# GCN0 phase: block-wise score products on 32-column array tiles, with a regrouped buffer for the left and right projections

A Trainium2 kernel in raw Bass, reviewed for correctness before it was run.

## The reference

~~~python
import numpy as np
import jax
import jax.numpy as jnp
def _softmax(x, axis=-1):
    return jax.nn.softmax(x, axis=axis)
def _gelu(x):
    return jax.nn.gelu(x, approximate=True)
def _silu(x):
    return jax.nn.silu(x)
def _sigmoid(x):
    return jax.nn.sigmoid(x)
def _layernorm(x, axis=-1, eps=1e-05):
    m = jnp.mean(x, axis=axis, keepdims=True)
    v = jnp.var(x, axis=axis, keepdims=True)
    return (x - m) / jnp.sqrt(v + eps)
def _scatter_add(tgt, idx, src, axis=0):
    return tgt.at[idx].add(src)
def _segment_sum(src, seg, n):
    return jax.ops.segment_sum(src, seg, n)
kernel_name = 'mk_adj_preln_d4_adj_r2_151433'
def setup_inputs(seed: int=0):
    np.random.seed(seed)
    _w = jnp.asarray
    def _rec_inputs():
        import jax
        import jax.numpy as jnp
        _gk = jax.random.key(seed)
        x = -0.0004039 + 1 * jax.random.normal(jax.random.fold_in(_gk, 1), (128, 64, 384), jnp.float32)
        _w = (1.0 + jnp.arange(64, dtype=jnp.float32)) ** (-0.5)
        _w = _w / _w.mean()
        _pij = jnp.clip(0.125 * _w[:, None] * _w[None, :], 0.0, 1.0)
        _a = jax.random.uniform(jax.random.fold_in(_gk, 2), (128, 64, 64)) < _pij
        _af = _a.astype(jnp.float32)
        adj = _af
        return (x, adj)
    x, adj = _rec_inputs()
    def _L0_gnn_setup():
        import jax, jax.numpy as jnp
        import numpy as np
        B, S, H, L = (32, 256, 384, 2)
        def _layer_norm(z, a, b, eps=0.001):
            mu = jnp.mean(z, axis=-1, keepdims=True)
            sigma = jnp.std(z, axis=-1, keepdims=True, ddof=1)
            return (z - mu) / (sigma + eps) * a + b
        key = jax.random.key(seed)
        ks = jax.random.split(key, 6)
        hidden_state = jax.random.normal(ks[0], (B, S, H), dtype=jnp.float32)
        adjacency_matrix = (jax.random.uniform(ks[1], (B, S, S)) < 0.2).astype(jnp.float32)
        W_left = 0.05 * jax.random.normal(ks[2], (L, H, H), dtype=jnp.float32)
        W_right = 0.05 * jax.random.normal(ks[3], (L, H, H), dtype=jnp.float32)
        W_lin = 0.05 * jax.random.normal(ks[4], (L, H, H), dtype=jnp.float32)
        b_lin = jnp.zeros((L, H), dtype=jnp.float32)
        ln_a = jnp.ones((L, H), dtype=jnp.float32)
        ln_b = jnp.zeros((L, H), dtype=jnp.float32)
        return {'hidden_state': hidden_state, 'adjacency_matrix': adjacency_matrix, 'W_left': W_left, 'W_right': W_right, 'W_lin': W_lin, 'b_lin': b_lin, 'ln_a': ln_a, 'ln_b': ln_b}
    _L0_gnn_all = _L0_gnn_setup()
    _L0_gnn_in = {k: v for k, v in _L0_gnn_all.items() if k in ('W_left', 'W_right', 'W_lin', 'b_lin', 'ln_a', 'ln_b')}
    del _L0_gnn_all
    def _L1_gnn_setup():
        import jax, jax.numpy as jnp
        import numpy as np
        NUM_HEADS = 12
        HIDDEN = 384
        HEAD = HIDDEN // NUM_HEADS
        B, N = (16, 256)
        key = jax.random.key(seed)
        ks = jax.random.split(key, 9)
        s = 0.02
        return {'x': jax.random.normal(ks[0], (B, N, HIDDEN), jnp.float32), 'spatial_encoding': jax.random.normal(ks[1], (B, N, N), jnp.float32), 'edge_encoding': jax.random.normal(ks[2], (B, N, N), jnp.float32), 'Wq': jax.random.normal(ks[3], (HIDDEN, HIDDEN), jnp.float32) * s, 'Wk': jax.random.normal(ks[4], (HIDDEN, HIDDEN), jnp.float32) * s, 'Wv': jax.random.normal(ks[5], (HIDDEN, HIDDEN), jnp.float32) * s, 'bv': jax.random.normal(ks[6], (HIDDEN,), jnp.float32) * s, 'Wo': jax.random.normal(ks[7], (HIDDEN, HIDDEN), jnp.float32) * s, 'bo': jax.random.normal(ks[8], (HIDDEN,), jnp.float32) * s}
    _L1_gnn_all = _L1_gnn_setup()
    _L1_gnn_in = {k: v for k, v in _L1_gnn_all.items() if k in ('Wq', 'Wk', 'Wv', 'bv', 'Wo', 'bo')}
    del _L1_gnn_all
    def _L2_gnn_setup():
        import jax, jax.numpy as jnp
        import numpy as np
        NUM_HEADS = 12
        HIDDEN = 384
        HEAD = HIDDEN // NUM_HEADS
        SCALE = HIDDEN ** (-0.5)
        key = jax.random.key(seed)
        ks = jax.random.split(key, 8)
        B, N = (16, 256)
        std = HIDDEN ** (-0.5)
        return {'x': jax.random.normal(ks[0], (B, N, HIDDEN), dtype=jnp.float32), 'encoding_bias': jax.random.normal(ks[1], (B, N, N), dtype=jnp.float32), 'Wq': jax.random.normal(ks[2], (HIDDEN, HIDDEN), dtype=jnp.float32) * std, 'Wk': jax.random.normal(ks[3], (HIDDEN, HIDDEN), dtype=jnp.float32) * std, 'Wv': jax.random.normal(ks[4], (HIDDEN, HIDDEN), dtype=jnp.float32) * std, 'bv': jax.random.normal(ks[5], (HIDDEN,), dtype=jnp.float32) * 0.01, 'Wo': jax.random.normal(ks[6], (HIDDEN, HIDDEN), dtype=jnp.float32) * std, 'bo': jax.random.normal(ks[7], (HIDDEN,), dtype=jnp.float32) * 0.01}
    _L2_gnn_all = _L2_gnn_setup()
    _L2_gnn_in = {k: v for k, v in _L2_gnn_all.items() if k in ('Wq', 'Wk', 'Wv', 'bv', 'Wo', 'bo')}
    del _L2_gnn_all
    def _L3_gnn_setup():
        import jax, jax.numpy as jnp
        import numpy as np
        LN_EPS = 1e-12
        def _digcn_forward(hidden_state, adjacency_matrix, Wl, bl, Ws, bs, Wr, br, ln_w, ln_b):
            B, S, D = hidden_state.shape
            temper = jnp.asarray(D, jnp.float32) ** 0.5
            i = jnp.arange(S)
            upper = (i[None, :] > i[:, None]).astype(hidden_state.dtype)
            lower = (i[None, :] < i[:, None]).astype(hidden_state.dtype)
            def layer(h, params):
                wl, b_l, ws, b_s, wr, b_r, g, beta = params
                u = jnp.einsum('bid,bjd->bij', h, h) / temper
                a = jax.nn.softmax(u, axis=-1)
                delta = a * adjacency_matrix
                attn = delta / (jnp.sum(delta, axis=-1, keepdims=True) + 1e-10)
                hl = h @ wl.T + b_l
                hs = h @ ws.T + b_s
                hr = h @ wr.T + b_r
                diag_a = jnp.diagonal(attn, axis1=1, axis2=2)
                ctx = jnp.einsum('bij,bjd->bid', attn * upper, hl) + diag_a[..., None] * hs + jnp.einsum('bij,bjd->bid', attn * lower, hr)
                mean = ctx.mean(-1, keepdims=True)
                var = ctx.var(-1, keepdims=True)
                o = (ctx - mean) / jnp.sqrt(var + LN_EPS) * g + beta
                return (jax.nn.relu(o), None)
            out, _ = jax.lax.scan(layer, hidden_state, (Wl, bl, Ws, bs, Wr, br, ln_w, ln_b))
            return out
        key = jax.random.key(seed)
        ks = jax.random.split(key, 6)
        B, S, D, L = (8, 512, 384, 2)
        scale = (1.0 / D) ** 0.5
        hidden_state = jax.random.normal(ks[0], (B, S, D), jnp.float32)
        adjacency_matrix = (jax.random.uniform(ks[1], (B, S, S)) < 0.05).astype(jnp.float32)
        Wl = jax.random.normal(ks[2], (L, D, D), jnp.float32) * scale
        Ws = jax.random.normal(ks[3], (L, D, D), jnp.float32) * scale
        Wr = jax.random.normal(ks[4], (L, D, D), jnp.float32) * scale
        bl = jnp.zeros((L, D), jnp.float32)
        bs = jnp.zeros((L, D), jnp.float32)
        br = jnp.zeros((L, D), jnp.float32)
        ln_w = jnp.ones((L, D), jnp.float32)
        ln_b = jnp.zeros((L, D), jnp.float32)
        return dict(hidden_state=hidden_state, adjacency_matrix=adjacency_matrix, Wl=Wl, bl=bl, Ws=Ws, bs=bs, Wr=Wr, br=br, ln_w=ln_w, ln_b=ln_b)
    _L3_gnn_all = _L3_gnn_setup()
    _L3_gnn_in = {k: v for k, v in _L3_gnn_all.items() if k in ('Wl', 'bl', 'Ws', 'bs', 'Wr', 'br', 'ln_w', 'ln_b')}
    del _L3_gnn_all
    return {'x': x, 'adj': adj, 'L0_gnn_W_left': _L0_gnn_in['W_left'], 'L0_gnn_W_right': _L0_gnn_in['W_right'], 'L0_gnn_W_lin': _L0_gnn_in['W_lin'], 'L0_gnn_b_lin': _L0_gnn_in['b_lin'], 'L0_gnn_ln_a': _L0_gnn_in['ln_a'], 'L0_gnn_ln_b': _L0_gnn_in['ln_b'], 'L1_gnn_Wq': _L1_gnn_in['Wq'], 'L1_gnn_Wk': _L1_gnn_in['Wk'], 'L1_gnn_Wv': _L1_gnn_in['Wv'], 'L1_gnn_bv': _L1_gnn_in['bv'], 'L1_gnn_Wo': _L1_gnn_in['Wo'], 'L1_gnn_bo': _L1_gnn_in['bo'], 'L2_gnn_Wq': _L2_gnn_in['Wq'], 'L2_gnn_Wk': _L2_gnn_in['Wk'], 'L2_gnn_Wv': _L2_gnn_in['Wv'], 'L2_gnn_bv': _L2_gnn_in['bv'], 'L2_gnn_Wo': _L2_gnn_in['Wo'], 'L2_gnn_bo': _L2_gnn_in['bo'], 'L3_gnn_Wl': _L3_gnn_in['Wl'], 'L3_gnn_bl': _L3_gnn_in['bl'], 'L3_gnn_Ws': _L3_gnn_in['Ws'], 'L3_gnn_bs': _L3_gnn_in['bs'], 'L3_gnn_Wr': _L3_gnn_in['Wr'], 'L3_gnn_br': _L3_gnn_in['br'], 'L3_gnn_ln_w': _L3_gnn_in['ln_w'], 'L3_gnn_ln_b': _L3_gnn_in['ln_b']}
def reference(x, adj, L0_gnn_W_left, L0_gnn_W_right, L0_gnn_W_lin, L0_gnn_b_lin, L0_gnn_ln_a, L0_gnn_ln_b, L1_gnn_Wq, L1_gnn_Wk, L1_gnn_Wv, L1_gnn_bv, L1_gnn_Wo, L1_gnn_bo, L2_gnn_Wq, L2_gnn_Wk, L2_gnn_Wv, L2_gnn_bv, L2_gnn_Wo, L2_gnn_bo, L3_gnn_Wl, L3_gnn_bl, L3_gnn_Ws, L3_gnn_bs, L3_gnn_Wr, L3_gnn_br, L3_gnn_ln_w, L3_gnn_ln_b):
    import jax
    import jax.numpy as jnp
    def _L0_gnn_ref(hidden_state, adjacency_matrix, W_left, W_right, W_lin, b_lin, ln_a, ln_b):
        import jax, jax.numpy as jnp
        import numpy as np
        B, S, H, L = (32, 256, 384, 2)
        def _layer_norm(z, a, b, eps=0.001):
            mu = jnp.mean(z, axis=-1, keepdims=True)
            sigma = jnp.std(z, axis=-1, keepdims=True, ddof=1)
            return (z - mu) / (sigma + eps) * a + b
        temper = float(np.sqrt(H))
        adj = adjacency_matrix
        adj_tri = jnp.triu(adj, k=1)
        diag_mask = jnp.triu(adj, k=0) - adj_tri
        h = hidden_state
        for l in range(L):
            m_left = jnp.einsum('bsh,oh->bso', h, W_left[l])
            m_right = jnp.einsum('bsh,oh->bso', h, W_right[l])
            u_left = jnp.einsum('bih,bjh->bij', h, m_left) / temper
            u_right = jnp.einsum('bih,bjh->bij', h, m_right) / temper
            u = u_left * adj_tri + u_left * diag_mask + u_right * jnp.swapaxes(adj_tri, 1, 2)
            delta_exp_u = jnp.exp(u) * adj
            attention = delta_exp_u / (jnp.sum(delta_exp_u, axis=2, keepdims=True) + 1e-10)
            h_lin = jnp.einsum('bsh,oh->bso', h, W_lin[l]) + b_lin[l]
            ctx = jnp.matmul(attention, h_lin)
            h = jax.nn.relu(_layer_norm(ctx, ln_a[l], ln_b[l]))
        return h
    def _L1_gnn_ref(x, spatial_encoding, edge_encoding, Wq, Wk, Wv, bv, Wo, bo):
        import jax, jax.numpy as jnp
        import numpy as np
        NUM_HEADS = 12
        HIDDEN = 384
        HEAD = HIDDEN // NUM_HEADS
        B, N = (16, 256)
        b, n, h = x.shape
        scale = jnp.asarray(HIDDEN, x.dtype) ** (-0.5)
        q = (x @ Wq.T).reshape(b, n, NUM_HEADS, HEAD)
        k = (x @ Wk.T).reshape(b, n, NUM_HEADS, HEAD)
        v = (x @ Wv.T + bv).reshape(b, n, NUM_HEADS, HEAD)
        bias = (spatial_encoding + edge_encoding)[:, None]
        scores = jnp.einsum('bqhd,bkhd->bhqk', q, k) * scale + bias
        row_nonzero = jnp.any(scores != 0, axis=-1, keepdims=True)
        scores = jnp.where(row_nonzero, scores, -jnp.inf)
        p = jax.nn.softmax(scores, axis=-1)
        p = jnp.nan_to_num(p)
        out = jnp.einsum('bhqk,bkhd->bqhd', p, v).reshape(b, n, h)
        return out @ Wo.T + bo
    def _L2_gnn_ref(x, encoding_bias, Wq, Wk, Wv, bv, Wo, bo):
        import jax, jax.numpy as jnp
        import numpy as np
        NUM_HEADS = 12
        HIDDEN = 384
        HEAD = HIDDEN // NUM_HEADS
        SCALE = HIDDEN ** (-0.5)
        B, N, _ = x.shape
        q = (x @ Wq.T).reshape(B, N, NUM_HEADS, HEAD)
        k = (x @ Wk.T).reshape(B, N, NUM_HEADS, HEAD)
        v = (x @ Wv.T + bv).reshape(B, N, NUM_HEADS, HEAD)
        a = jnp.einsum('bnhd,bmhd->bhnm', q, k) * SCALE + encoding_bias[:, None, :, :]
        pad_mask = jnp.all(a == 0, axis=-1)
        a = jnp.where(pad_mask[..., None], -jnp.inf, a)
        a = jax.nn.softmax(a, axis=-1)
        a = jnp.nan_to_num(a)
        o = jnp.einsum('bhnm,bmhd->bnhd', a, v).reshape(B, N, HIDDEN)
        return o @ Wo.T + bo
    def _L3_gnn_ref(hidden_state, adjacency_matrix, Wl, bl, Ws, bs, Wr, br, ln_w, ln_b):
        import jax, jax.numpy as jnp
        import numpy as np
        LN_EPS = 1e-12
        def _digcn_forward(hidden_state, adjacency_matrix, Wl, bl, Ws, bs, Wr, br, ln_w, ln_b):
            B, S, D = hidden_state.shape
            temper = jnp.asarray(D, jnp.float32) ** 0.5
            i = jnp.arange(S)
            upper = (i[None, :] > i[:, None]).astype(hidden_state.dtype)
            lower = (i[None, :] < i[:, None]).astype(hidden_state.dtype)
            def layer(h, params):
                wl, b_l, ws, b_s, wr, b_r, g, beta = params
                u = jnp.einsum('bid,bjd->bij', h, h) / temper
                a = jax.nn.softmax(u, axis=-1)
                delta = a * adjacency_matrix
                attn = delta / (jnp.sum(delta, axis=-1, keepdims=True) + 1e-10)
                hl = h @ wl.T + b_l
                hs = h @ ws.T + b_s
                hr = h @ wr.T + b_r
                diag_a = jnp.diagonal(attn, axis1=1, axis2=2)
                ctx = jnp.einsum('bij,bjd->bid', attn * upper, hl) + diag_a[..., None] * hs + jnp.einsum('bij,bjd->bid', attn * lower, hr)
                mean = ctx.mean(-1, keepdims=True)
                var = ctx.var(-1, keepdims=True)
                o = (ctx - mean) / jnp.sqrt(var + LN_EPS) * g + beta
                return (jax.nn.relu(o), None)
            out, _ = jax.lax.scan(layer, hidden_state, (Wl, bl, Ws, bs, Wr, br, ln_w, ln_b))
            return out
        return _digcn_forward(hidden_state, adjacency_matrix, Wl, bl, Ws, bs, Wr, br, ln_w, ln_b)
    h = jnp.maximum(_layernorm(x, axis=-1), 0.0)
    x = x + _L0_gnn_ref(h, adj, L0_gnn_W_left, L0_gnn_W_right, L0_gnn_W_lin, L0_gnn_b_lin, L0_gnn_ln_a, L0_gnn_ln_b)
    h = jnp.maximum(_layernorm(x, axis=-1), 0.0)
    x = x + _L1_gnn_ref(h, adj, adj, L1_gnn_Wq, L1_gnn_Wk, L1_gnn_Wv, L1_gnn_bv, L1_gnn_Wo, L1_gnn_bo)
    h = jnp.maximum(_layernorm(x, axis=-1), 0.0)
    x = x + _L2_gnn_ref(h, adj, L2_gnn_Wq, L2_gnn_Wk, L2_gnn_Wv, L2_gnn_bv, L2_gnn_Wo, L2_gnn_bo)
    h = jnp.maximum(_layernorm(x, axis=-1), 0.0)
    x = x + _L3_gnn_ref(h, adj, L3_gnn_Wl, L3_gnn_bl, L3_gnn_Ws, L3_gnn_bs, L3_gnn_Wr, L3_gnn_br, L3_gnn_ln_w, L3_gnn_ln_b)
    return x
_drawn_inputs = setup_inputs
def setup_inputs(seed=0):
    import zlib
    import numpy as np
    out = dict(_drawn_inputs(seed))
    spreads = {'L0_gnn_b_lin': (0.0, 0.1),
     'L0_gnn_ln_a': (1.0, 0.2),
     'L0_gnn_ln_b': (0.0, 0.1),
     'L3_gnn_bl': (0.0, 0.1),
     'L3_gnn_bs': (0.0, 0.275),
     'L3_gnn_br': (0.0, 0.1),
     'L3_gnn_ln_w': (1.0, 0.2),
     'L3_gnn_ln_b': (0.0, 0.1)}
    factors = {'L0_gnn_W_right': 3.428,
     'L1_gnn_Wq': 28.985,
     'L1_gnn_Wk': 29.193,
     'L1_gnn_bv': 8.0,
     'L1_gnn_bo': 4.215,
     'L2_gnn_Wq': 8.0,
     'L2_gnn_Wk': 8.0,
     'L2_gnn_bv': 7.921,
     'L2_gnn_bo': 8.0}
    for name, (base, spread) in spreads.items():
        noise = np.random.default_rng([zlib.crc32(name.encode()), seed]).standard_normal(out[name].shape)
        drawn = base * np.exp(spread * noise) if base else spread * noise
        out[name] = jnp.asarray(drawn.astype(out[name].dtype))
    for name, factor in factors.items():
        out[name] = (out[name] * factor).astype(out[name].dtype)
    return out
~~~

## The kernel before

This version passed the check below.

Parts that the change does not touch are left out, as marked.

~~~python
from contextlib import ExitStack
import numpy as np
from concourse import mybir
GRAPHS, NODES, FEAT = 128, 64, 384
P = 128
C = FEAT // P
T = 2
TOK = T * P
STREAMS = 2
GROUPS = GRAPHS * NODES // TOK
ITER = GROUPS // STREAMS
HEADS = 12
HD = FEAT // HEADS
HT = HEADS * T
HPC = P // HD
BANK = 512
MATS = 6
STAGED = 4
EARLY = range(2)
LN_EPS = 1e-5
GCN0_ORDERS = [
    "aT_1.0' mr_1.1' hT_0.0 agg_1.0' u_1.1' lin_1.1' mr_0.0 aT_1.1' ml_0.0 hT_0.1 u_0.0 lin_0.0 aT_0.0 "
# ... lines 23 to 33 left out
PT_BANK = (0, 2, 3)
ATT_ORDERS = [
# ... lines 36 to 57 left out
ALU = mybir.AluOpType
ACT = mybir.ActivationFunctionType
F32 = mybir.dt.float32
F32R = mybir.dt.float32r
AX = mybir.AxisListType
# ... lines 63 to 91 left out
def wide(ps, bank):
    return ps[:, bank:bank + 2, :].rearrange("p a b -> p (a b)")[:, 0:C * TOK].rearrange("p (c t) -> p c t", c=C)
def take_waits(pe):
    pe.nop(nofuse=True)
def quarters():
    half = FEAT // 2
    return [(t, slice(k * half, (k + 1) * half)) for t in range(T) for k in range(2)]
def counts(order, stages):
    return [Count(order, s, stages) for s in range(STREAMS)]
# ... lines 101 to 113 left out
def exact_product(nc, out, terms):
    for k, (lhs_hi, lhs_lo, rhs_hi, rhs_lo) in enumerate(terms):
        nc.tensor.matmul(out, lhs_hi, rhs_hi, start=(k == 0), stop=False)
        nc.tensor.matmul(out, lhs_hi, rhs_lo, start=False, stop=False)
        last = nc.tensor.matmul(out, lhs_lo, rhs_hi, start=False, stop=(k == len(terms) - 1))
    return last
class Shared:
# ... lines 121 to 123 left out
def weight_split(nc, g, phase, mats, act, dve):
    if act is not None:
        for m in mats:
            weights_wait(act, g, phase, m)
            nc.scalar.activation(g.w_hi[:, m], g.w_raw[:, m], ACT.Copy).then_inc(g.hi_split[phase], 1)
    if dve is not None:
        for m in mats:
# ... lines 131 to 196 left out
def phase_sems(nc, g, ctx, phase):
    m = Sems()
    def sem(name):
        return ctx.enter_context(nc.semaphore(f"{name}_{phase}"))
# ... lines 201 to 209 left out
def gcn0_phase(nc, g, phase, x_out, b_lin, gain, beta, ln_cols):
    TEMPER = float(np.sqrt(FEAT))
    LEFT, RIGHT, LIN = range(3)
    UNBIASED = float(np.sqrt(FEAT / (FEAT - 1.0)))
    pe_order, act_order, dve_order, pool_order = engine_orders(GCN0_ORDERS)
    def both(stages_):
        return {f"{st}_{l}": [f"{name}_{l}" for name in names] for l in range(2) for st, names in stages_.items()}
    PE = counts(pe_order, both({n: [n] for n in ["hT", "ml", "mr", "lin", "u", "aT", "agg"]}))
    AC = counts(act_order, {"norm": ["h"], **both({"hT": ["hT"], "ml": ["ml"], "mr": ["mr"], "soft": ["e"],
                                                   "aT": ["aT"], "z": ["z"]})})
    DV = counts(dve_order, {"stat": ["stats", "aggr"], "gain": ["gain"], "beta": ["beta"], "out": ["xout"],
                            **both({"split": ["t_hi", "t_lo"], "lin": ["lin"], "soft": ["w", "u"],
                                    "att": ["ea"], "sum": ["asum", "asum_eps", "rasum"],
                                    "agg": ["lstats", "laggr"], "ln": ["lsig", "lrstd", "n"]})})
    PO = counts(pool_order, {"stat": ["eps", "rstd", "shift"], "adj_0": ["adj_0", "clr_0"],
                             "adj_1": ["adj_1", "clr_1"], "agg_0": ["lstd_0"], "agg_1": ["lstd_1"]})
    with ExitStack() as ctx:
        def sb(name, shape, dt=F32):
            return ctx.enter_context(nc.sbuf_tensor(f"{name}_{phase}", shape, dt))
        sems = phase_sems(nc, g, ctx, phase)
        pe_done, act_done, dve_done, pool_done = sems.pe_done, sems.act_done, sems.dve_done, sems.pool_done
        lin_row = [sb(f"lin_row{l}", [P, FEAT]) for l in range(2)]
        gain_row, beta_row = sb("gain_row", [P, FEAT]), sb("beta_row", [P, FEAT])
        cols = sb("ln_cols", [P, 2, C])
        rows = [(lin_row[0][:], b_lin[0]), (lin_row[1][:], b_lin[1]), (gain_row[:], gain[1]), (beta_row[:], beta[1])]
        params_count = 16 * (len(rows) + 1)
        bufs = []
        for s in range(STREAMS):
            b = Buf()
            b.xin, b.adjin = g.xin[s], g.adjin[s]
            b.x = sb(f"x{s}", [P, T, FEAT])
            b.adj = sb(f"adj{s}", [P, 2, T, NODES])
            b.clr = sb(f"clr{s}", [P, 2, T, 2, NODES])
            b.st = sb(f"st{s}", [P, T, 6])
            b.mv = sb(f"mv{s}", [P, T, 2])
            b.rstd = sb(f"rstd{s}", [P, T])
            b.x_st = sb(f"x_st{s}", [P, T, 6])
            b.x_mv = sb(f"x_mv{s}", [P, T, 2])
            b.x_rstd = sb(f"x_rstd{s}", [P, T])
            b.x_shift = sb(f"x_shift{s}", [P, T])
            b.h = sb(f"h{s}", [P, T, FEAT])
            b.t_hi = sb(f"t_hi{s}", [P, C, TOK], F32R)
            b.t_lo = sb(f"t_lo{s}", [P, C, TOK], F32R)
            b.hT = sb(f"hT{s}", [P, C, TOK])
            b.mlr = sb(f"mlr{s}", [P, C, 2, TOK])
            b.hw = sb(f"hw{s}", [P, T, FEAT])
            b.w = sb(f"w{s}", [P, T, 2, NODES])
            b.d = sb(f"d{s}", [P, T, NODES])
            b.ea = sb(f"ea{s}", [P, T, NODES])
            b.asum = sb(f"asum{s}", [P, T])
            b.rasum = sb(f"rasum{s}", [P, T])
            b.aT = sb(f"aT{s}", [P, P])
            b.z = [sb(f"z{l}_{s}", [P, T, FEAT]) for l in range(2)]
            b.xout = sb(f"xout{s}", [P, T, FEAT])
            b.ps = g.ps[s]
            b.rows = [wide(b.ps, 0), wide(b.ps, 2)]
            b.e = [b.ps[:, 3 - 2 * l, P:2 * P].rearrange("p (t k) -> p t k", t=T) for l in range(2)]
            bufs.append(b)
        block = ctx.enter_context(nc.Block())
        @block.sync
        def _(sp):
            def adj_free(s, i):
                sp.wait_ge(pool_done[s], PO[s].all(i, ("clr_0", 0), ("clr_1", 0)))
            def x_free(s, i):
                sp.wait_ge(act_done[s], AC[s]("h", i))
            def x_new(s, i):
                sp.wait_ge(dve_done[s], DV[s]("xout", i))
            def x_again(s, i):
                sp.dma_start(bufs[s].x[:], g.sources[phase][0][i * STREAMS + s]).then_inc(sems.x_again[s], 16)
            sp.dma_start(g.w_raw[:, :STAGED], g.weights[0][:, :STAGED]).then_inc(g.weights_in[0], 16)
            for dst, src in g.const_loads:
                sp.dma_start(dst, src).then_inc(g.const_in, 16)
            sp.dma_start(cols[:], ln_cols).then_inc(sems.params_in, 16)
            move_program(nc, sp, g, phase, 6, rows, x_out, bufs, sems, adj_free, x_free, x_new, x_again)
        @block.gpsimd
        def _(pool):
            nc.gpsimd.memset(g.neg_half[:], -0.5).then_inc(g.powers, 1)
            nc.gpsimd.memset(g.ones[:], 1.0).then_inc(g.powers, 1)
            nc.gpsimd.memset(g.pos_half[:], 0.5).then_inc(g.powers, 1)
            nc.gpsimd.memset(g.neg_one[:], -1.0).then_inc(g.powers, 1)
            nc.gpsimd.memset(g.log_tiny[:], float(np.log(1e-10))).then_inc(g.powers, 1)
            pool.wait_ge(g.powers, 5)
            pool.wait_ge(g.const_in, g.const_count)
            def stat(s, i):
                b = bufs[s]
                pool.wait_ge(dve_done[s], DV[s]("aggr", i))
# ... lines 296 to 318 left out
                def stage(s, i):
                    b = bufs[s]
                    pool.wait_ge(dve_done[s], DV[s](f"laggr_{l}", i))
                    nc.gpsimd.tensor_tensor(b.rstd[:], b.mv[:, :, 1], g.pos_half[:, 0:T],
                                            ALU.pow).then_inc(pool_done[s], 1)
                return stage
            run_stages(pool, pool_order, {"stat": stat, "adj_0": adj(0), "adj_1": adj(1),
                                          "agg_0": agg(0), "agg_1": agg(1)})
        @block.scalar
        def _(act):
            weight_split(nc, g, phase, EARLY, act, None)
            def norm(s, i):
                b = bufs[s]
                act.wait_ge(pool_done[s], PO[s]("shift", i))
                if later(i):
                    act.wait_ge(pe_done[s], PE[s]("hT_0", i - 1))
                for t in range(T):
                    ins = nc.scalar.activation(b.h[:, t], b.xin[:, t], ACT.Relu, bias=b.x_shift[:, t:t + 1],
                                               scale=b.x_rstd[:, t:t + 1])
                ins.then_inc(act_done[s], 1)
            def layer(l):
                def hT(s, i):
                    b = bufs[s]
                    if l == 0:
                        act.wait_ge(pe_done[s], PE[s].all(i, ("hT_0", 0), ("u_1", 1)))
                        if later(i):
                            act.wait_ge(dve_done[s], DV[s]("t_lo_1", i - 1))
                        nc.scalar.activation(b.hT[:], b.rows[0], ACT.Copy).then_inc(act_done[s], 1)
                        if first(s, i):
                            weight_split(nc, g, phase, range(len(EARLY), 6), act, None)
                            act.wait_ge(sems.params_in, params_count)
                        return
                    act.wait_ge(pe_done[s], PE[s]("hT_1", i))
                    act.wait_ge(dve_done[s], DV[s]("t_lo_0", i))
                    for c in range(C):
                        ins = nc.scalar.activation(b.hT[:, c], b.rows[1][:, c], ACT.Relu, bias=cols[:, 1, c:c + 1],
                                                   scale=cols[:, 0, c:c + 1])
                    ins.then_inc(act_done[s], 1)
                def ml(s, i):
                    b = bufs[s]
                    act.wait_ge(pe_done[s], PE[s](f"ml_{l}", i))
                    nc.scalar.activation(b.mlr[:, :, 0], b.rows[l], ACT.Copy).then_inc(act_done[s], 1)
                def mr(s, i):
                    b = bufs[s]
                    act.wait_ge(pe_done[s], PE[s](f"mr_{l}", i))
                    nc.scalar.activation(b.mlr[:, :, 1], b.rows[1 - l], ACT.Copy).then_inc(act_done[s], 1)
                def soft(s, i):
                    b = bufs[s]
                    act.wait_ge(dve_done[s], DV[s](f"u_{l}", i))
                    nc.scalar.activation(b.e[l], b.d[:], ACT.Exp).then_inc(act_done[s], 1)
                def aT(s, i):
                    b = bufs[s]
                    act.wait_ge(pe_done[s], PE[s](f"aT_{l}", i))
                    nc.scalar.activation(b.aT[:], b.ps[:, 3 - 2 * l, 0:P], ACT.Copy).then_inc(act_done[s], 1)
                def z(s, i):
                    b = bufs[s]
                    act.wait_ge(pe_done[s], PE[s](f"agg_{l}", i))
                    act.wait_ge(dve_done[s], DV[s].all(i, (f"rasum_{l}", 0), *([("xout", 1)] if l == 1 else [])))
                    for k in range(T):
                        ins = nc.scalar.activation(b.z[l][:, k], b.ps[:, 2 * l + k, 0:FEAT], ACT.Copy,
                                                   scale=b.rasum[:, k:k + 1])
                    ins.then_inc(act_done[s], 1)
                return {f"z_{l}": z, f"hT_{l}": hT, f"ml_{l}": ml, f"mr_{l}": mr, f"soft_{l}": soft, f"aT_{l}": aT}
            run_stages(act, act_order, {"norm": norm, **layer(0), **layer(1)})
        @block.vector
        def _(dve):
            for s in range(STREAMS):
                nc.vector.memset(g.mark[:, s:s + 1], 0.0).then_inc(sems.stored[s], 1)
            def wait_own(s, name, i):
                dve.wait_ge(dve_done[s], DV[s](name, i))
            def stat(s, i):
                b = bufs[s]
                dve.wait_ge(sems.x_in[s], 16 * (i + 1))
                for t in range(T):
                    ins = nc.vector.bn_stats(b.x_st[:, t], b.xin[:, t])
                ins.then_inc(dve_done[s], 1)
                wait_own(s, "stats", i)
                nc.vector.memset(g.pad[:], 0.0)
                for t in range(T):
                    ins = nc.vector.bn_aggr(b.x_mv[:, t], b.x_st[:, t])
                ins.then_inc(dve_done[s], 1)
                if first(s, i):
                    weight_split(nc, g, phase, EARLY, None, dve)
            def gain(s, i):
                b = bufs[s]
                wait_own(s, "n_1", i)
                nc.vector.tensor_tensor(b.z[1][:], b.z[1][:], gain_row[:].unsqueeze(1).broadcast_to([P, T, FEAT]),
# ... lines 406 to 487 left out
            run_stages(dve, dve_order, {"stat": stat, "gain": gain, "beta": beta, "out": out, **layer(0), **layer(1)})
        @block.tensor
        def _(pe):
            pe.wait_ge(g.const_in, g.const_count)
            def layer(l):
                def hT(s, i):
                    b = bufs[s]
                    if l == 0:
                        pe.wait_ge(act_done[s], AC[s].all(i, ("h", 0), ("aT_1", 1)))
                    else:
                        pe.wait_ge(dve_done[s], DV[s]("n_0", i))
                    rows = b.h if l == 0 else b.z[0]
                    for t in range(T):
                        for c in range(C):
                            mm = nc.tensor.transpose(b.rows[l][:, c, t * P:(t + 1) * P],
                                                     rows[:, t, c * P:(c + 1) * P], g.ident[:])
                    mm.then_inc(pe_done[s], 1)
                def project_T(b, out, m):
                    for o in range(C):
                        mm = exact_product(nc, out[:, o], [
                            (g.w_hi[:, 3 * l + m, c, o * P:(o + 1) * P], g.w_lo[:, 3 * l + m, c, o * P:(o + 1) * P],
                             b.t_hi[:, c], b.t_lo[:, c]) for c in range(C)])
                    return mm
                def ml(s, i):
                    weights_made(pe, g, phase, 3 * l + LEFT, i)
                    pe.wait_ge(dve_done[s], DV[s](f"t_lo_{l}", i))
                    project_T(bufs[s], bufs[s].rows[l], LEFT).then_inc(pe_done[s], 1)
                def mr(s, i):
                    weights_made(pe, g, phase, 3 * l + RIGHT, i)
                    pe.wait_ge(dve_done[s], DV[s](f"t_lo_{l}", i))
                    if l == 0 and later(i):
                        pe.wait_ge(act_done[s], AC[s]("z_1", i - 1))
                    project_T(bufs[s], bufs[s].rows[1 - l], RIGHT).then_inc(pe_done[s], 1)
                def lin(s, i):
                    b = bufs[s]
                    weights_made(pe, g, phase, 3 * l + LIN, i)
                    pe.wait_ge(act_done[s], AC[s](f"ml_{l}", i))
                    for t in range(T):
                        at = slice(t * P, (t + 1) * P)
                        mm = exact_product(nc, b.ps[:, 2 * l + t, 0:FEAT], [
                            (b.t_hi[:, c, at], b.t_lo[:, c, at], g.w_hi[:, 3 * l + LIN, c], g.w_lo[:, 3 * l + LIN, c])
                            for c in range(C)])
                    mm.then_inc(pe_done[s], 1)
                def u(s, i):
                    b = bufs[s]
                    pe.wait_ge(act_done[s], AC[s].all(i, (f"ml_{l}", 0), (f"mr_{l}", 0)))
                    for half in range(2):
                        for c in range(C):
                            for t in range(T):
                                at = t * P + half * NODES
                                mm = nc.tensor.matmul(
                                    b.ps[t * NODES:(t + 1) * NODES, 2 - 2 * l, half * P:(half + 1) * P],
                                    b.hT[:, c, at:at + NODES], b.mlr[:, c, :, at:at + NODES],
                                    start=(c == 0), stop=(c == C - 1))
                    mm.then_inc(pe_done[s], 1)
                def aT(s, i):
                    b = bufs[s]
                    pe.wait_ge(dve_done[s], DV[s](f"ea_{l}", i))
                    nc.tensor.transpose(b.ps[:, 3 - 2 * l, 0:P], b.ea[:].rearrange("p t k -> p (t k)"), g.ident[:])\
                        .then_inc(pe_done[s], 1)
                def agg(s, i):
                    b = bufs[s]
                    pe.wait_ge(dve_done[s], DV[s](f"lin_{l}", i))
                    pe.wait_ge(act_done[s], AC[s](f"aT_{l}", i))
                    take_waits(pe)
                    for half in range(2):
                        rows = slice(half * NODES, (half + 1) * NODES)
                        for t in range(T):
                            to = slice(t * NODES, (t + 1) * NODES)
                            mm = nc.tensor.matmul(b.ps[to, 2 * l + half, 0:FEAT], b.aT[rows, to], b.hw[rows, t],
                                                  start=True, stop=True, tile_position=(half * NODES, t * NODES))
                    mm.then_inc(pe_done[s], 1)
                return {f"hT_{l}": hT, f"ml_{l}": ml, f"mr_{l}": mr, f"lin_{l}": lin, f"u_{l}": u, f"aT_{l}": aT,
                        f"agg_{l}": agg}
            run_stages(pe, pe_order, {**layer(0), **layer(1)})
def attention_phase(nc, g, phase, bias_times, x_out, bv, bo):
    SCALE = float(FEAT) ** -0.5
    WQ, WK, WV, WO = range(4)
    pe_order, act_order, dve_order, pool_order = engine_orders(ATT_ORDERS)
    PE = counts(pe_order, {n: [n] for n in ["hT", "q", "k", "v", "scores", "pt0", "pt1", "pt2", "pv0", "pv1",
                                         "pv2", "out"]})
    AC = counts(act_order, {"norm": ["h"], "hT": ["t_hi"], "q": ["q"], "k": ["k"], "exp": ["e"],
                            "pt0": ["pt0"], "pt1": ["pt1"], "pt2": ["pt2"], "pv": ["o_hi"]})
    DV = counts(dve_order, {"stat": ["stats", "aggr"], "hT": ["t_lo"], "v": ["v"],
                            "soft": ["s", "max", "diff", "absmax"], "fac": ["sum", "rsum", "factor"],
                            "pv": ["o_lo"], "out": ["xout"]})
    PO = counts(pool_order, {"stat": ["eps", "rstd", "shift"], "bias": ["bias"], "xb": ["xb"], "p": ["p0", "p1", "p2"]})
    with ExitStack() as ctx:
        def sb(name, shape, dt=F32):
            return ctx.enter_context(nc.sbuf_tensor(f"{name}_{phase}", shape, dt))
        sems = phase_sems(nc, g, ctx, phase)
        pe_done, act_done, dve_done, pool_done = sems.pe_done, sems.act_done, sems.dve_done, sems.pool_done
        bv_row = sb("bv_row", [P, FEAT])
        bo_row = sb("bo_row", [P, FEAT])
        bias_factor = sb("bias_factor", [P, T, NODES])
        bufs = []
        for s in range(STREAMS):
# ... lines 585 to 592 left out
            b.h = sb(f"h{s}", [P, T, FEAT])
            b.t_hi = sb(f"t_hi{s}", [P, C, TOK], F32R)
            b.t_lo = sb(f"t_lo{s}", [P, C, TOK], F32R)
            b.q = sb(f"q{s}", [P, C, TOK])
            b.k = sb(f"k{s}", [P, C, TOK])
            b.v = sb(f"v{s}", [P, T, FEAT])
            b.s = sb(f"s{s}", [P, C, HPC, T * NODES])
# ... lines 600 to 627 left out
        def _(pool):
# ... lines 629 to 649 left out
            def xb(s, i):
# ... lines 651 to 654 left out
                pool.wait_ge(sems.stored[s], 16 * i + 1)
                for rows, at in quarters():
                    ins = nc.gpsimd.tensor_tensor(b.xout[:, rows, at], b.xin[:, rows, at], bo_row[:, at], ALU.add)
                ins.then_inc(pool_done[s], 1)
            def p(s, i):
# ... lines 660 to 668 left out
        def _(act):
# ... lines 670 to 679 left out
            def hT(s, i):
                b = bufs[s]
                act.wait_ge(pe_done[s], PE[s].all(i, ("hT", 0), ("q", 1), ("k", 1), ("v", 1)))
                nc.scalar.activation(b.t_hi[:], b.ps_row2, ACT.Copy).then_inc(act_done[s], 1)
                if first(s, i):
                    weight_split(nc, g, phase, range(len(EARLY), 4), act, None)
            def q(s, i):
                b = bufs[s]
                act.wait_ge(pe_done[s], PE[s]("q", i))
                nc.scalar.activation(b.q[:], b.ps_row, ACT.Copy).then_inc(act_done[s], 1)
            def k(s, i):
                b = bufs[s]
                act.wait_ge(pe_done[s], PE[s]("k", i))
                nc.scalar.activation(b.k[:], b.ps_row2, ACT.Copy).then_inc(act_done[s], 1)
            def exp(s, i):
                b = bufs[s]
                act.wait_ge(dve_done[s], DV[s]("diff", i))
                nc.scalar.activation(b.e[:], b.e[:], ACT.Exp, scale=SCALE).then_inc(act_done[s], 1)
            def pt(c):
                def stage(s, i):
                    b = bufs[s]
                    act.wait_ge(pe_done[s], PE[s](f"pt{c}", i))
                    nc.scalar.activation(b.pT[:, HPC * c:HPC * c + HPC], b.ps[:, PT_BANK[c], :], ACT.Copy)\
                        .then_inc(act_done[s], 1)
                return stage
            def pv(s, i):
                b = bufs[s]
                act.wait_ge(pe_done[s], PE[s]("pv2", i))
                nc.scalar.activation(b.o_hi_by_graph, b.ps_o, ACT.Copy).then_inc(act_done[s], 1)
            run_stages(act, act_order, {"norm": norm, "hT": hT, "q": q, "k": k, "exp": exp,
                                        "pt0": pt(0), "pt1": pt(1), "pt2": pt(2), "pv": pv})
        @block.vector
        def _(dve):
# ... lines 713 to 779 left out
            run_stages(dve, dve_order, {"stat": stat, "hT": hT, "v": v, "soft": soft,
                                        "fac": fac, "pv": pv, "out": out})
        @block.tensor
        def _(pe):
            pe.wait_ge(g.const_in, g.const_count)
            def hT(s, i):
                b = bufs[s]
                pe.wait_ge(act_done[s], AC[s].all(i, ("h", 0), ("pt1", 1), ("pt2", 1)))
                for c in range(C):
                    for t in range(T):
                        mm = nc.tensor.transpose(b.ps_row2[:, c, t * P:(t + 1) * P],
                                                 b.h[:, t, c * P:(c + 1) * P], g.ident[:])
                mm.then_inc(pe_done[s], 1)
# ... lines 793 to 806 left out
            def v(s, i):
# ... lines 808 to 810 left out
                for t in range(T):
                    at = slice(t * P, (t + 1) * P)
                    mm = exact_product(nc, b.ps[:, t, 0:FEAT], [
                        (b.t_hi[:, c, at], b.t_lo[:, c, at], g.w_hi[:, WV, c], g.w_lo[:, WV, c])
                        for c in range(C)])
                mm.then_inc(pe_done[s], 1)
            def scores(s, i):
# ... lines 818 to 820 left out
                for c in range(C):
                    for gr in range(2):
                        for t in range(T):
                            at = t * P + gr * NODES
                            for r in range(HPC):
                                mm = nc.tensor.matmul(
                                    b.ps[t * NODES:(t + 1) * NODES, r, c * P + gr * NODES:c * P + (gr + 1) * NODES],
                                    b.q[r * HD:(r + 1) * HD, c, at:at + NODES],
                                    b.k[r * HD:(r + 1) * HD, c, at:at + NODES],
                                    start=True, stop=True, tile_position=(r * HD, t * NODES))
                mm.then_inc(pe_done[s], 1)
            def pt(c):
                def stage(s, i):
                    b = bufs[s]
                    pe.wait_ge(pool_done[s], PO[s](f"p{c}", i))
                    for r in range(HPC):
                        mm = nc.tensor.transpose(b.ps[:, PT_BANK[c], r * P:(r + 1) * P], b.e[:, c, r], g.ident[:])
                    mm.then_inc(pe_done[s], 1)
                return stage
            def pv(c):
                def stage(s, i):
# ... lines 842 to 844 left out
                    for t in range(T):
                        for gr in range(2):
                            rows = slice(gr * NODES, (gr + 1) * NODES)
                            for r in range(HPC):
                                h = c * HPC + r
                                mm = nc.tensor.matmul(
                                    b.ps[r * HD:(r + 1) * HD, gr, c * P + t * NODES:c * P + (t + 1) * NODES],
                                    b.v[rows, t, h * HD:(h + 1) * HD], b.pT[rows, h, t * NODES:(t + 1) * NODES],
                                    start=True, stop=True, tile_position=(gr * NODES, r * HD))
                    mm.then_inc(pe_done[s], 1)
                return stage
# ... lines 856 to 869 left out
def gcn3_phase(nc, g, phase, x_out, w_rows, gain, beta, ln_cols):
    TEMPER = float(np.sqrt(FEAT))
    UPPER, ON, LOWER = range(3)
# ... lines 873 to 875 left out
    PE = counts(pe_order, both({n: [n] for n in ["hT", "w0", "w1", "w2", "u", "aT", "agg"]}))
    AC = counts(act_order, {"norm": ["h"], **both({"hT": ["hT"], "swap": ["swap"], "w0": ["w0"], "w1": ["w1"], "soft": ["e"],
                                                   "tiny": ["tiny"], "on": ["on"]})})
    DV = counts(dve_order, {"stat": ["stats", "aggr"], "out": ["xout"],
# ... lines 880 to 882 left out
    PO = counts(pool_order, {"stat": ["eps", "rstd", "shift"], "adj_0": ["adj_0"], "adj_1": ["adj_1"], "z": ["zg", "z"],
                             **both({"w0": ["w0"], "w1": ["w1"], "on": ["eye"], "diag": ["diag"], "agg": ["lstd"]})})
    with ExitStack() as ctx:
        def sb(name, shape, dt=F32):
            return ctx.enter_context(nc.sbuf_tensor(f"{name}_{phase}", shape, dt))
# ... lines 888 to 896 left out
        for s in range(STREAMS):
# ... lines 898 to 908 left out
            b.h = sb(f"h{s}", [P, T, FEAT])
            b.t_hi = sb(f"t_hi{s}", [P, C, TOK], F32R)
            b.t_lo = sb(f"t_lo{s}", [P, C, TOK], F32R)
            b.hT = sb(f"hT{s}", [P, C, TOK])
            b.swap_hi = sb(f"swap_hi{s}", [P, 2, C * T, NODES], F32R)
            b.swap_lo = sb(f"swap_lo{s}", [P, 2, C * T, NODES], F32R)
# ... lines 915 to 947 left out
        def _(pool):
# ... lines 949 to 971 left out
            def z(s, i):
                b = bufs[s]
                pool.wait_ge(dve_done[s], DV[s]("n_1", i))
                for rows, at in quarters():
                    ins = nc.gpsimd.tensor_tensor(b.n[1][:, rows, at], b.n[1][:, rows, at], gain_row[:, at], ALU.mult)
                ins.then_inc(pool_done[s], 1)
                pool.wait_ge(pool_done[s], PO[s]("zg", i))
                for rows, at in quarters():
                    ins = nc.gpsimd.tensor_tensor(b.n[1][:, rows, at], b.n[1][:, rows, at], beta_row[:, at], ALU.add)
                ins.then_inc(pool_done[s], 1)
            def layer(l):
                def w(m):
                    def stage(s, i):
                        b = bufs[s]
                        pool.wait_ge(act_done[s], AC[s](f"w{m}_{l}", i))
                        if first(s, i):
                            pool.wait_ge(sems.params_in, params_count)
                        for rows, at in quarters():
                            ins = nc.gpsimd.tensor_tensor(b.hw[:, rows, m, at], b.hw[:, rows, m, at],
                                                          w_row[l][m][:, at], ALU.add)
                        ins.then_inc(pool_done[s], 1)
                    return stage
# ... lines 994 to 1011 left out
        def _(act):
# ... lines 1013 to 1022 left out
            def layer(l):
                def hT(s, i):
                    b = bufs[s]
                    if l == 0:
                        act.wait_ge(pe_done[s], PE[s].all(i, ("hT_0", 0), ("u_1", 1)))
                        if later(i):
                            act.wait_ge(dve_done[s], DV[s]("t_lo_1", i - 1))
                        nc.scalar.activation(b.hT[:], b.ps_row, ACT.Copy).then_inc(act_done[s], 1)
                        if first(s, i):
                            weight_split(nc, g, phase, range(len(EARLY), 6), act, None)
# ... lines 1033 to 1040 left out
                def swap(s, i):
# ... lines 1042 to 1045 left out
                    elif later(i):
                        act.wait_ge(pe_done[s], PE[s]("w1_1", i - 1))
                    for to, of in ((b.swap_hi, b.t_hi), (b.swap_lo, b.t_lo)):
                        ins = nc.scalar.activation(
                            to[:].rearrange("p h m k -> p m h k"),
                            of[:].bitcast(F32).rearrange("p c (t h k) -> p (c t) h k", t=T, h=2), ACT.Copy)
                    ins.then_inc(act_done[s], 1)
                def w(m):
                    def stage(s, i):
                        b = bufs[s]
                        act.wait_ge(pe_done[s], PE[s](f"w{m}_{l}", i))
                        if l == 0 and later(i):
                            act.wait_ge(dve_done[s], DV[s]("ctx_1", i - 1))
                        nc.scalar.activation(b.hw[:, :, m], b.ps_w[m], ACT.Copy).then_inc(act_done[s], 1)
                    return stage
                def soft(s, i):
# ... lines 1062 to 1069 left out
                def on(s, i):
# ... lines 1071 to 1074 left out
                    for k in range(T):
                        ins = nc.scalar.activation(b.ons[:, k], b.hw[:, k, ON], ACT.Copy, scale=b.diag[:, k:k + 1])
                    ins.then_inc(act_done[s], 1)
                return {f"tiny_{l}": tiny, f"on_{l}": on, f"hT_{l}": hT, f"swap_{l}": swap, f"soft_{l}": soft, f"w0_{l}": w(0), f"w1_{l}": w(1)}
            run_stages(act, act_order, {"norm": norm, **layer(0), **layer(1)})
        @block.vector
        def _(dve):
# ... lines 1082 to 1188 left out
            run_stages(dve, dve_order, {"stat": stat, "out": out, **layer(0), **layer(1)})
        @block.tensor
        def _(pe):
            pe.wait_ge(g.const_in, g.const_count)
            def layer(l):
                def hT(s, i):
# ... lines 1195 to 1202 left out
                    for t in range(T):
                        for c in range(C):
                            mm = nc.tensor.transpose(b.ps_row[:, c, t * P:(t + 1) * P],
                                                     rows[:, t, c * P:(c + 1) * P], g.ident[:])
                    mm.then_inc(pe_done[s], 1)
# ... lines 1208 to 1231 left out
                def u(s, i):
                    b = bufs[s]
                    pe.wait_ge(act_done[s], AC[s](f"hT_{l}", i))
                    for half in range(2):
                        for c in range(C):
                            for t in range(T):
                                at = slice(t * P + half * NODES, t * P + (half + 1) * NODES)
                                mm = nc.tensor.matmul(
                                    b.ps[t * NODES:(t + 1) * NODES, 0, half * NODES:(half + 1) * NODES],
                                    b.hT[:, c, at], b.hT[:, c, at], start=(c == 0), stop=(c == C - 1))
                    mm.then_inc(pe_done[s], 1)
                def aT(s, i):
                    b = bufs[s]
                    pe.wait_ge(dve_done[s], DV[s](f"ea_{l}", i))
                    nc.tensor.transpose(b.ps[:, 0, 2 * P:3 * P], b.ea[:, 0].rearrange("p t k -> p (t k)"), g.ident[:])\
                        .then_inc(pe_done[s], 1)
                def agg(s, i):
# ... lines 1249 to 1252 left out
                    for k, m in enumerate((UPPER, LOWER)):
                        for half in range(2):
                            rows = slice(half * NODES, (half + 1) * NODES)
                            for t in range(T):
                                to = slice(t * NODES, (t + 1) * NODES)
                                mm = nc.tensor.matmul(b.ps[to, 2 + half, 0:FEAT], b.aT[rows, k, to],
                                                      b.hw[rows, t, m], start=(k == 0), stop=(k == 1),
                                                      tile_position=(half * NODES, t * NODES))
                    mm.then_inc(pe_done[s], 1)
                return {f"hT_{l}": hT, f"u_{l}": u, f"aT_{l}": aT, f"agg_{l}": agg, f"w0_{l}": w0, f"w1_{l}": w1,
                        f"w2_{l}": w2}
            run_stages(pe, pe_order, {**layer(0), **layer(1)})
def graph_stack(nc, x, adj, w0, w1, w2, w3, rows0, rows1, rows2, rows3, cols0, cols3, ident, tri, eye, parts,
                out):
    with ExitStack() as ctx:
        def sb(name, shape, dt=F32):
            return ctx.enter_context(nc.sbuf_tensor(name, shape, dt))
        def sem(name):
            return ctx.enter_context(nc.semaphore(name))
# ... lines 1272 to 1287 left out
        g.ps = [ctx.enter_context(nc.psum_tensor(f"ps{s}", [P, 4, BANK], F32)) for s in range(STREAMS)]
# ... lines 1289 to 1304 left out
        between = [nc.dram_tensor(f"x_after_{k}", (GRAPHS, NODES, FEAT), F32, kind="Internal").ap()
# ... lines 1306 to 1312 left out
def kernel(**inputs):
# ... lines 1314 to 1332 left out
    blocks = np.tile(np.stack([above, below]).astype(np.float32).transpose(2, 0, 1), (P // NODES, 1, P // NODES))
    arrays = {
# ... lines 1335 to 1343 left out
        "tri": np.ascontiguousarray(np.tile(tri.transpose(1, 0, 2), (P // NODES, 1, 1))),
        "eye": np.ascontiguousarray(np.tile(on.astype(np.float32), (P // NODES, 1))),
# ... lines 1346 to 1353 left out
    at = {name: nc.dram_tensor(f"in_{name}", a.shape, mybir.dt.from_np(a.dtype), kind="ExternalInput").ap()
          for name, a in arrays.items()}
    out = nc.dram_tensor("out", (GRAPHS, NODES, FEAT), F32, kind="ExternalOutput").ap()
    graph_stack(nc, at["x"], at["adj"], at["w0"], at["w1"], at["w2"], at["w3"],
                *[[at[name] for name in names] for names in rows],
                at["cols0"], at["cols3"], at["ident"], at["tri"], at["eye"], at["parts"], out)
    got = run_bass_kernel_spmd(nc, [{f"in_{name}": a for name, a in arrays.items()}], core_ids=[0])
    return got.results[0]["out"]
~~~

## The change

The first graph layer uses the left scores only on and above the diagonal and the right scores only below it, so a quarter of each 64 by 128 score block is never needed. The change cuts each graph's score product into two blocks of 32 query rows. Each block gets the 96 adjacent columns it can use and its own 32-column tile of the PE array. `mlr` is laid out per graph, with the left and right projections of one graph side by side, so that the 96 columns form one contiguous moving operand.

~~~diff
--- before.py
+++ after.py
@@ -250,9 +250,9 @@
             b.h = sb(f"h{s}", [P, T, FEAT])
             b.t_hi = sb(f"t_hi{s}", [P, C, TOK], F32R)
             b.t_lo = sb(f"t_lo{s}", [P, C, TOK], F32R)
             b.hT = sb(f"hT{s}", [P, C, TOK])
-            b.mlr = sb(f"mlr{s}", [P, C, 2, TOK])
+            b.mlr = sb(f"mlr{s}", [P, C * TOK // NODES, 2, NODES])
             b.hw = sb(f"hw{s}", [P, T, FEAT])
             b.w = sb(f"w{s}", [P, T, 2, NODES])
             b.d = sb(f"d{s}", [P, T, NODES])
             b.ea = sb(f"ea{s}", [P, T, NODES])
@@ -356,13 +356,15 @@
                     ins.then_inc(act_done[s], 1)
                 def ml(s, i):
                     b = bufs[s]
                     act.wait_ge(pe_done[s], PE[s](f"ml_{l}", i))
-                    nc.scalar.activation(b.mlr[:, :, 0], b.rows[l], ACT.Copy).then_inc(act_done[s], 1)
+                    nc.scalar.activation(b.mlr[:, :, 0], b.rows[l].rearrange("p c (g j) -> p c g j", j=NODES),
+                                         ACT.Copy).then_inc(act_done[s], 1)
                 def mr(s, i):
                     b = bufs[s]
                     act.wait_ge(pe_done[s], PE[s](f"mr_{l}", i))
-                    nc.scalar.activation(b.mlr[:, :, 1], b.rows[1 - l], ACT.Copy).then_inc(act_done[s], 1)
+                    nc.scalar.activation(b.mlr[:, :, 1], b.rows[1 - l].rearrange("p c (g j) -> p c g j", j=NODES),
+                                         ACT.Copy).then_inc(act_done[s], 1)
                 def soft(s, i):
                     b = bufs[s]
                     act.wait_ge(dve_done[s], DV[s](f"u_{l}", i))
                     nc.scalar.activation(b.e[l], b.d[:], ACT.Exp).then_inc(act_done[s], 1)
@@ -533,13 +535,17 @@
                     pe.wait_ge(act_done[s], AC[s].all(i, (f"ml_{l}", 0), (f"mr_{l}", 0)))
                     for half in range(2):
                         for c in range(C):
                             for t in range(T):
-                                at = t * P + half * NODES
-                                mm = nc.tensor.matmul(
-                                    b.ps[t * NODES:(t + 1) * NODES, 2 - 2 * l, half * P:(half + 1) * P],
-                                    b.hT[:, c, at:at + NODES], b.mlr[:, c, :, at:at + NODES],
-                                    start=(c == 0), stop=(c == C - 1))
+                                for blk in range(2):
+                                    first_token = t * P + half * NODES + blk * HD
+                                    to = t * NODES + blk * HD
+                                    wanted = slice(blk * HD, blk * HD + 3 * HD)
+                                    mm = nc.tensor.matmul(
+                                        b.ps[to:to + HD, 2 - 2 * l, half * P:(half + 1) * P][:, wanted],
+                                        b.hT[:, c, first_token:first_token + HD],
+                                        b.mlr[:, c * T * 2 + t * 2 + half].rearrange("p k j -> p (k j)")[:, wanted],
+                                        start=(c == 0), stop=(c == C - 1), tile_position=(0, to))
                     mm.then_inc(pe_done[s], 1)
                 def aT(s, i):
                     b = bufs[s]
                     pe.wait_ge(dve_done[s], DV[s](f"ea_{l}", i))
~~~

## The check

The check is the build for the chip, then a run in the instruction-level simulator with its race detector on. The run must end, and the outputs must be finite and agree with the reference within bounds. The ways it can end:

A. it passes
B. a data race: two accesses to the same memory (SBUF, PSUM or DRAM) that nothing orders, a PSUM bank conflict among them
C. a semaphore race: a wait that different increments can meet, or an increment or clear that is not ordered with a wait and can change what the wait sees
D. deadlock or hang: instructions wait on each other for ever, whether the build finds the cycle, the simulator stops, or the run times out
E. NaN or inf turns up in an output or on the way
F. wrong values: finite, but they differ from the reference by more than the check allows
G. a read of memory that was never written or still holds another tile's data, or an access out of bounds
H. the build refuses the kernel: no space, an operand or instruction that the hardware rules do not allow, or a check of the builder such as low-precision accumulation
I. the chip stops the program with an error

## The review, before the run

**Layout of `mlr`.** The size per partition is unchanged: 3·2·256 = 12·2·64 = 1536 floats. `b.rows[l]` is `[128, 3, 256]`, and splitting 256 into 4·64 streams it in the order c, g, j. The destination `b.mlr[:, :, 0]` is `[128, 12, 64]`, so element (c, g, j) lands in group 4c+g. The reader takes `c * T * 2 + t * 2 + half`, and token t·128 + half·64 + j has g = 2t + half. They agree.

**Operand ranks.** The ACT source now has three free dims (3, 4, 64) and the output two (12, 64), with 768 elements on each side. The passing version already copies `b.ps[:, PT_BANK[c], :]` (512) into `b.pT[:, HPC * c:HPC * c + HPC]` (4 by 128), so equal ranks are not demanded. That output may collapse to one run while the new one cannot, so a little doubt remains.

**Score indices.** The stationary operand is `b.hT[:, c, first_token:first_token + HD]`, 32 tokens from row blk·32 of graph (t, half). The output starts at `to` = t·64 + blk·32, the same partition as before. Columns are 0..95 for blk 0 and 32..127 for blk 1.
- Rows 0..31 need left j ≥ i, which is any of columns 0..63. They need right j < i ≤ 31, which is within 64..94. All are computed.
- Rows 32..63 need left j ≥ 32, which is columns 32..63, and right j < 63, which is 64..126. All are computed.

**Columns no longer written.** Columns 96..127 for blk 0 and 0..31 for blk 1 keep older PSUM contents, and VectorE's hidden `soft` stage presumably still reads the whole 2·64 block. Layer 0 scores sit in bank 2, columns 0..255. `mr_0` wrote those just before, on all 128 partitions, through `rows[1][:, 0]`. Layer 1 uses bank 0, which `mr_1` filled through `rows[0][:, 0]`. So even on the first trip the leftovers are finite right projections, not NaN fill.

The reference uses neither left below the diagonal nor right on or above it. The kernel must therefore already discard those entries, and `clr`, `[P, 2, T, 2, NODES]`, has the shape for it. Zero times a finite value is harmless. That mask code is not visible, so this place deserves the least trust.

**PSUM written bits.** The Trainium skill's PSUM page says a starting matmul clears the bits, not the data, over the bank in the quadrants it writes. Each (t, blk) pair is exactly one quadrant: 0, 32, 64 or 96. `half` is outside `c`, so only one group is open per quadrant. Half 1's start clears the bits over half 0's finished columns, as it did before, and VectorE read those correctly.

**Array tiles.** K = 128, M = 32, `tile_position=(0, to)` matches the output's start partition. `pv` already uses column 96 with fp32 and M = 32. All tiles share the full row group, so no two row tiles write one bank and quadrant. `take_waits` stands before `agg`, whose tiles use different row halves. The old `u` ran two 64-column tiles behind a fused wait without it.

**Ordering.** `u` still waits for `AC[s].all(i, (f"ml_{l}", 0), (f"mr_{l}", 0))`. This covers both writes to `mlr` and ACT's read of the bank being overwritten. `ml` waits for PE's `ml_{l}`, which follows the previous `u` on that stream, so `mlr` is not refilled early. A VectorE wait on `u` also covers `mr`'s write, since PE completes matmuls in order and both count on `pe_done[s]`.

**Counts.** ML, MR and U each still increment once per trip. Only the last of 24 matmuls carries the increment, as in `agg` and `pv`. No wait value changes, so no new deadlock or semaphore race appears.

**Numerics.** Each kept score is the same fp32 sum over c = 0..2.

Chances: A 88%, B 2%, C 0.5%, D 0.5%, E 2%, F 3%, G 1%, H 2.5%, I 0.5%.

Forecast: A

## The result

The version passed the check. It also gave the right result on a Trainium2 chip.

## Which parts matter

Each of these was run through the same check:

- the change without its part at lines 360 to 360 (from `nc.scalar.activation(b.mlr[:, :, 0], b.rows[l], ACT.Copy).then_inc(act`) of the kernel before: passed the check
- the change without its part at lines 364 to 364 (from `nc.scalar.activation(b.mlr[:, :, 1], b.rows[1 - l], ACT.Copy).then_inc`) of the kernel before: passed the check
- the change without its part at lines 537 to 541 (from `at = t * P + half * NODES`) of the kernel before: was refused by the build ("IndexError: slice (Some(128), Some(192), None) for dimension 3 is out of range [0, 64] for [128, 12, 2, 64] /   line 564, in _: run_stages(pe, pe_order, {**layer(0), **layer(1)}) /   line 107, in run_stages: round_of(0)")

## Why

The regrouped buffer, the column windows, the PSUM leftovers and the column tiles carry the risk.

**Producer and consumer of `mlr` agree.** The copies fill 12 groups of 64 in the order c, g, j. The reader takes `b.mlr[:, c * T * 2 + t * 2 + half]`, and token t·128 + half·64 + j lies in group 2t + half of chunk c. Swapping the two factors to `half * 2 + t` would, where t and half differ, pair a graph's queries with another graph's projections and give finite wrong values (not run).

The run that kept the old `u` with the new buffer was refused with "IndexError: slice (Some(128), Some(192), None) for dimension 3 is out of range [0, 64] for [128, 12, 2, 64]". The layout and the reader therefore have to change together.

**Neither `rearrange` call on its own is what holds it up.** Leaving out either one alone passed. In each of those runs a `[128, 3, 256]` source fed a `[128, 12, 64]` destination. Both sides count 768 elements, and the elements pair off in order. Leaving out both at once was not run.

**Every needed score is computed.** For blk 0 the window is columns 0..95, and rows 0..31 need left columns at or above the diagonal and right columns 64..94. For blk 1 it is columns 32..127, and rows 32..63 need left columns 32..63 and right columns 64..126. At the low end there is no spare column: row 0 needs column 0 and row 32 needs column 32. At the high end each block has one spare column, 95 for blk 0 and 127 for blk 1. Using window 0..95 for both blocks would leave right columns 96..126 of rows 32..63 holding old projections. These are finite and wrong, and no NaN would betray them (not run).

**The columns that `u` skips hold finite data.** `mr` runs first and writes `b.rows[1 - l]`. Its chunk c = 0 covers columns 0..255 of bank 2 for layer 0 and of bank 0 for layer 1, on all partitions. That is exactly the bank and range named by `2 - 2 * l` and `half * P:(half + 1) * P`. Neither `ml_0` nor `lin_0`, which use banks 0 and 1, touches bank 2 in between. Had the scores gone to a bank region that no matmul filled first, the skipped columns could have held never-written memory (not run).

**Accumulation groups stay apart.** The Trainium skill's PSUM page states that a starting matmul clears the written-bits of its bank on the 32-partition quadrants it writes. Each (t, blk) output is one such quadrant, and c = 0, 1, 2 finish for one `half` before the next `half` starts there. Moving `half` inside `c` would let one half's start clear the other half's bits in the middle of its sum.

**Order is unchanged.** `pe.wait_ge(act_done[s], AC[s].all(i, (f"ml_{l}", 0), (f"mr_{l}", 0)))` still covers both writes into `mlr` and ACT's read of the score bank. Refilling `mlr` for layer 1 needs `mr_1` and `ml_1`, which both wait for `t_lo_1`; the chain back through `hT_1`, `n_0`, `agg_0`, `aT_0` and `u_0` has VectorE links in lines that are not printed. For the next trip, `mr_0` waits for `z_1` of trip i - 1. The 24 matmuls of `u` still give one increment, on the last.

The evidence does not show VectorE's masking code. The pass shows that the skipped entries do not move the result past the bounds, but not which instruction drops them. Nor does it show whether the change is faster.

## On a chip

A simulator pass leaves open how four column tiles, each writing its own quadrant of one bank, behave on silicon; the PSUM page says that a mistake with the written-bits there gives wrong numbers and no error. Here the chip run closes this for the result, since it was right on a Trainium2. Nothing shown gives its speed.

## The review in hindsight

The forecast was right. The deciding step was tracing what the unwritten columns hold: "So even on the first trip the leftovers are finite right projections, not NaN fill." It came from comparing the bank and columns of `rows[1 - l]`, c = 0, with those of the scores, and it closes one way to fail for a kernel that stops writing part of a region that is still read.

The column count for each block and the quadrant argument for the written-bits were also worked out with numbers.

The doubt about operand ranks, "That output may collapse to one run while the new one cannot, so a little doubt remains", is now settled. The change's (3, 4, 64) source passed, and so did the plain (3, 256) source with either `rearrange` left out.

One step was thin: "`ml` waits for PE's `ml_{l}`, which follows the previous `u` on that stream" states the order without showing the chain. The visible lines give part of it for layer 1, through `n_0`, `agg_0`, `aT_0` and `u_0`; VectorE's links in that chain are not printed. Across trips it runs through `mr_0`'s wait for `z_1`, plus `mr_0` standing before `ml_0` in the visible order of stream 0, again with a VectorE link that is not printed.

## What to carry to other kernels

When a product is cut down to the part that is used, list the columns no longer written and find the last writer of each: a reader of the whole block needs finite data there on the first trip too, and it must discard that data. Then check the narrowed window against the first and the last row of each block, since a window that is too short can leave finite stale values. On trn2, keep accumulation groups that are open at once and each begin with a starting matmul in different banks or 32-partition quadrants. Change a buffer's layout and its readers together; here the old reader on the new layout was refused at build.
